# A change to a kernel

A Trainium2 kernel in raw Bass. Each change is traced through the code before it is run; then its result is given, and at the end why.

## The inputs

From the reference program:

~~~python
kernel_name = 'mk_macaron_d2_jaxref_r8_5d2359'
~~~

The reference program's inputs, by name, type and shape:

~~~text
L0_attn_hidden_states: float32 [4, 1024, 128]
L0_attn_W_in: float32 [512, 128]
L0_attn_conv_w1: float32 [256, 4]
L0_attn_conv_b1: float32 [256]
L0_attn_conv_w2: float32 [256, 4]
L0_attn_conv_b2: float32 [256]
L0_attn_conv_gates: float32 [2]
L0_attn_W_x: float32 [96, 256]
L0_attn_W_dt: float32 [256, 64]
L0_attn_b_dt: float32 [256]
L0_attn_A_log: float32 [256, 16]
L0_attn_D_param: float32 [256]
L0_attn_W_out: float32 [128, 256]
L0_ffn_W_r: float32 [128, 128]
L0_ffn_W_k: float32 [128, 128]
L0_ffn_W_v: float32 [128, 128]
L0_ffn_mu_r: float32 [128]
L0_ffn_mu_k: float32 [128]
L1_attn_gamma: float32 [128]
L1_attn_w_qkv: float32 [3072, 128]
L1_attn_w_out: float32 [128, 1024]
L1_ffn_router_w: float32 [8, 128]
L1_ffn_w1: float32 [8, 512, 128]
L1_ffn_b1: float32 [8, 512]
L1_ffn_w2: float32 [8, 128, 512]
L1_ffn_b2: float32 [8, 128]
~~~

## The kernel

This version passes the check below. Parts that the changes do not touch are left out, as marked.

~~~python
from contextlib import ExitStack
import numpy as np
import concourse.bass as bass
from concourse import mybir
F32 = mybir.dt.float32
F32R = mybir.dt.float32r
BF16 = mybir.dt.bfloat16
I32 = mybir.dt.int32
U32 = mybir.dt.uint32
ALU = mybir.AluOpType
ACT = mybir.ActivationFunctionType
AX = mybir.AxisListType
P = 128
B, L, D = 4, 1024, 128
NT = B * L // P
TB = L // P
CH = 512
HALVES = L // CH
HALO = 6
LN_EPS = 1e-5
NB = 2
NS = 16
R = 64
BC = 2 * NS
# ... lines 25 to 32 left out
class Scope:
# ... lines 34 to 42 left out
    def sb(self, name, shape, dt=F32):
        return self.stack.enter_context(self.nc.sbuf_tensor(f"{self.tag}_{name}", shape, dt))
    def ps(self, name, shape, dt=F32):
        return self.stack.enter_context(self.nc.psum_tensor(f"{self.tag}_{name}", shape, dt))
    def sem(self, name):
        handle = self.nc.alloc_semaphore(f"{self.tag}_{name}")
        self.sems.append(handle)
        return handle
# ... lines 51 to 79 left out
def layernorm_phase(nc, g, tag, keep_tokens=False, rms_gamma=None):
    with Scope(nc, tag) as s:
# ... lines 82 to 103 left out
        def _(dve):
# ... lines 105 to 109 left out
            dve.tensor_tensor(diff, stats[:, :, 1], stats[:, :, 4], ALU.subtract).then_inc(chain, 1)
            dve.tensor_tensor(total, stats[:, :, 1], stats[:, :, 4], ALU.add).then_inc(chain, 1)
            dve.tensor_tensor(m2, stats[:, :, 2], stats[:, :, 5], ALU.add).then_inc(chain, 1)
# ... lines 113 to 115 left out
            dve.tensor_scalar(m2, m2, 1.0 / D, 0.0 if rms_gamma is not None else LN_EPS, ALU.mult, ALU.add)\
               .then_inc(chain, 1)
            dve.wait_ge(chain, 6)
            if rms_gamma is None:
                dve.scalar_tensor_tensor(out=var, in0=diff, scalar=0.25, in1=m2, op0=ALU.mult, op1=ALU.add)\
                   .then_inc(var_ready, 1)
            else:
                dve.scalar_tensor_tensor(out=lengths, in0=diff, scalar=0.25, in1=m2, op0=ALU.mult, op1=ALU.add)\
                   .then_inc(lengths_ready, 1)
                dve.wait_ge(lengths_ready, 1)
                dve.tensor_scalar(var, lengths, LN_EPS, None, ALU.add).then_inc(var_ready, 1)
# ... lines 127 to 142 left out
            with dve.Fori(0, B // 2) as pair:
                for c in range(SLOTS):
# ... lines 145 to 147 left out
                    for j in range(3):
                        t = pair * 2 * TB + (c * 4 + j)
                        last = dve.tensor_scalar(stage[:, c, j, :], g.x[:, t, :], mean[:, bass.ds(t, 1)],
                                                 rstd[:, bass.ds(t, 1)], ALU.subtract, ALU.mult)
# ... lines 152 to 162 left out
        def _(act):
            act.sem_inc(psT_free, SLOTS)
# ... lines 165 to 168 left out
            def normalise(pair, c):
                if keep_tokens:
                    act.wait_ge(rows_kept[c], 16 * pair + 16)
                    act.sem_inc(waited, 1)
# ... lines 173 to 175 left out
            def take(pair, c):
                act.wait_ge(transposed, SLOTS * pair + c + 1)
                act.sem_inc(waited, 1)
                h = c % HALVES
                out = g.xnT[:, 2 * pair + c // HALVES, HALO + h * CH:HALO + (h + 1) * CH]
                if rms_gamma is None:
                    act.activation(out, psT[:, c, :], ACT.Copy).then_inc(psT_free, 1)
# ... lines 183 to 190 left out
        if keep_tokens:
            @block.sync
            def _(sp):
                for c in range(SLOTS):
                    sp.sem_inc(rows_kept[c], 16)
                with sp.Fori(0, B // 2) as pair:
                    for c in range(SLOTS):
                        sp.wait_ge(staged, SLOTS * pair + c + 1)
                        sp.wait_ge(staged_too, SLOTS * pair + c + 1)
                        rows = bass.ds(pair * 2 * L + c * CH, CH)
                        sp.dma_start(g.token_rows[rows, :].rearrange("(j p) c -> p j c", p=P), stage[:, c, :, :])\
                            .then_inc(rows_kept[c], 16)
                for c in range(SLOTS):
                    sp.wait_ge(rows_kept[c], 16 * (B // 2 + 1))
def ffn_phase(nc, g, tag):
# ... lines 206 to 211 stand in the diff
        gate = s.sb("gate", [P, HALVES, CH])
        prod = s.sb("prod", [P, HALVES, CH])
        ps_r = s.ps("ps_r", [P, HALVES, CH])
        ps_k = s.ps("ps_k", [P, HALVES, CH])
        ps_v = s.ps("ps_v", [P, HALVES, CH])
        ps_t = s.ps("ps_t", [P, HALVES, CH])
        consts = s.sem("consts")
        waited = s.sem("waited")
        part_ready = s.sem("part_ready")
        mix_ready = s.sem("mix_ready")
        r_ready = s.sem("r_ready")
        k_ready = s.sem("k_ready")
        gate_ready = s.sem("gate_ready")
# ... lines 225 to 229 left out
        added = s.sem("added")
        block = s.block()
        PARTS = 2 * HALVES
        def sequence(b):
            return b if isinstance(b, int) else b % B
        @block.scalar
        def _(act):
            def parts(b):
                for h in range(HALVES):
                    for k in range(2):
                        act.wait_ge(mix_ready, PARTS * b + 2 * h + k + 1)
                        act.sem_inc(waited, 1)
# ... lines 242 to 247 stand in the diff
                    act.wait_ge(r_ready, HALVES * b + h + 1)
                    act.wait_ge(prod_ready, HALVES * b + h + 1)
                    act.activation(gate[:, h, :], ps_r[:, h, :], ACT.Sigmoid).then_inc(gate_ready, 1)
                    act.wait_ge(k_ready, HALVES * b + h + 1)
                    act.wait_ge(v_ready, HALVES * b + h + 1)
                    act.activation(relu[:, h, :], ps_k[:, h, :], ACT.Relu).then_inc(relu_ready, 1)
                    act.wait_ge(relu_ready, HALVES * b + h + 1)
                    act.activation(relu[:, h, :], relu[:, h, :], ACT.Square).then_inc(square_ready, 1)
                parts(b + 1)
        @block.tensor
        def _(pe):
            def project(b):
# ... lines 260 to 269 left out
            pe.sem_inc(v_ready, HALVES)
# ... lines 271 to 284 left out
        def _(dve):
            def mix(b):
                for h in range(HALVES):
                    for k in range(2):
# ... lines 289 to 292 left out
                        dve.scalar_tensor_tensor(out=mixed[:, h, k, :], in0=g.xnT[:, sequence(b), lo:lo + CH],
                                                 scalar=one_minus[:, k:k + 1], in1=part[:, h, k, :],
                                                 op0=ALU.mult, op1=ALU.add).then_inc(mix_ready, 1)
            dve.wait_ge(g.loaded, g.LOADED)
            dve.tensor_scalar(one_minus[:, :], mu[:, :], -1.0, 1.0, ALU.mult, ALU.add).then_inc(consts, 1)
            dve.wait_ge(consts, 1)
            dve.sem_inc(mix_ready, PARTS)
            dve.sem_inc(prod_ready, HALVES)
            dve.sem_inc(added, HALVES)
            mix(0)
            with dve.Fori(0, B) as b:
# ... lines 304 to 307 left out
                    dve.tensor_tensor(prod[:, h, :], gate[:, h, :], ps_v[:, h, :], ALU.mult).then_inc(prod_ready, 1)
                for h in range(HALVES):
                    dve.wait_ge(back, HALVES * b + h + 1)
                    x = g.x[:, bass.ds(b * TB + h * 4, 4), :]
                    dve.scalar_tensor_tensor(out=x, in0=ps_t[:, h, :].rearrange("p (j c) -> p j c", j=4), scalar=0.5,
                                             in1=x, op0=ALU.mult, op1=ALU.add).then_inc(added, 1)
def mamba_phase(nc, g, A):
    with Scope(nc, "mamba") as s_:
        xc = s_.sb("xc", [P, 2, NB, L])
        zs = s_.sb("zs", [P, 2, NB, L])
        delta = s_.sb("delta", [P, 2, NB, L])
        u = s_.sb("u", [P, 2, NB, L])
# ... lines 320 to 343 stand in the diff
        taps_hi = s_.sem("taps_hi")
        x_hi = s_.sem("x_hi")
        x_lo = s_.sem("x_lo")
        waited = s_.sem("waited")
        gate_exp = s_.sem("gate_exp")
        consts = s_.sem("consts")
        neg_a_ready = s_.sem("neg_a_ready")
        taps_lo = s_.sem("taps_lo")
        pick_steps = s_.sem("pick_steps")
        conv_ready = s_.sem("conv_ready")
        silu_ready = s_.sem("silu_ready")
        xc_part = s_.sem("xc_part")
# ... lines 356 to 359 left out
        low_copied = s_.sem("low_copied")
        bc_split = s_.sem("bc_split")
        bc_rest_ready = s_.sem("bc_rest_ready")
        bc_ready = s_.sem("bc_ready")
        dt_ready = s_.sem("dt_ready")
        v_ready = s_.sem("v_ready")
        mag_ready = s_.sem("mag_ready")
        ex_ready = s_.sem("ex_ready")
        ln_ready = s_.sem("ln_ready")
        delta_steps = s_.sem("delta_steps")
        delta_ready = s_.sem("delta_ready")
        u_ready = s_.sem("u_ready")
        b_spread = s_.sem("b_spread")
        c_spread = s_.sem("c_spread")
        c_copied = s_.sem("c_copied")
        decay_ready = s_.sem("decay_ready")
# ... lines 376 to 382 stand in the diff
        added = s_.sem("added")
        block = s_.block()
        C00, C01, Z0, LB0, DT0 = ("C", 0, 0), ("C", 0, 1), ("Z", 0, 0), ("LB", 0, 0), ("DT", 0, 0)
        C10, C11, Z1, LB1, DT1 = ("C", 1, 0), ("C", 1, 1), ("Z", 1, 0), ("LB", 1, 0), ("DT", 1, 0)
        jobs = {0: C00, 1: C01, 3: Z0, 4: LB0, 6: DT0, 7: C10, 8: C11, 9: Z1, 10: LB1, 11: DT1}
        OUT = 2
        SPLIT = 12
        AHEAD = 4
        first_jobs = [(C00, 0), (C01, 4), (C10, 2), (LB0, 6), (C11, 0), (DT0, 4), (LB1, 6), (DT1, 2), (Z0, 0), (Z1, 4)]
        def cols(h):
            return slice(h * CH, (h + 1) * CH)
        def flat(two_banks):
# ... lines 395 to 397 left out
        def there(b):
            return not isinstance(b, int) or b < B
        def run(eng, first, prepare, state_step):
# ... lines 401 to 404 left out
            def both(turn):
                for k in range(2):
                    for n in range(AHEAD, NS + AHEAD):
                        state_step(2 * turn + k + n // NS, (k + n // NS) % 2, n % NS, True)
# ... lines 409 to 412 left out
        def _(pool):
            def make_u(b, p, h):
                pool.wait_ge(xc_ready, 4 * b + 2 * h + 4)
                pool.wait_ge(delta_ready, 2 * b + h + 2)
                if not first_of_all(b):
                    pool.wait_ge(projected, b)
                pool.tensor_tensor(u[:, p, :, cols(h)], delta[:, p, :, cols(h)], xc[:, p, :, cols(h)], ALU.mult)\
                    .then_inc(u_ready, 1)
            def first():
                pool.memset(pick[:, :], 0.0).then_inc(pick_steps, 1)
                for part in range(3):
                    pool.wait_ge(pick_steps, 1 + part)
                    pool.affine_select(out=pick[:, :], in_=pick[:, :], compare_op=ALU.not_equal, fill=1.0,
# ... lines 426 to 442 stand in the diff
            run(pool, first, prepare, state_step)
        @block.scalar
        def _(act):
            def first():
                act.wait_ge(g.loaded, g.LOADED)
                split(0)
                for blk in range(NB):
                    act.wait_ge(taps_made, blk + 1)
# ... lines 451 to 457 stand in the diff
                    act.sem_inc(waited, 1)
                act.activation(xn[:, 0, :], g.xnT[:, b % B, :], ACT.Copy).then_inc(x_hi, 1)
            def job(b, p, kind, h, blk, at=0):
                half = 2 * b + h
                if kind == "C":
                    act.wait_ge(xc_ready, 2 * half + blk + 1)
                    if not first_of_all(b):
                        act.wait_ge(y_part, 2 * b)
                    for k, to in enumerate((xc[:, p, blk, cols(h)], silu[:, blk, :])):
                        act.wait_ge(conv_ready, 4 * half + 2 * blk + k + 1)
                        last = act.activation(to, bank[:, at + k, :], ACT.Silu, bias=g.conv_b[:, blk, k:k + 1])
                    last.then_inc(silu_ready, 1)
                elif kind == "Z":
                    act.wait_ge(z_ready, half + 1)
                    if not first_of_all(b):
                        act.wait_ge(y_ready, 2 * b)
# ... lines 474 to 487 stand in the diff
                    for k in range(NB):
                        last = act.activation(v[:, k, :], bank[:, at + k, :], ACT.Identity, bias=g.b_dt[:, k:k + 1])
                    last.then_inc(v_ready, 1)
                    act.wait_ge(v_ready, half + 1)
                    act.activation(ex[:, :, :], v[:, :, :], ACT.Abs).then_inc(mag_ready, 1)
                    act.wait_ge(mag_ready, half + 1)
                    act.activation(ex[:, :, :], ex[:, :, :], ACT.Exp, scale=-1.0).then_inc(ex_ready, 1)
                    act.wait_ge(ex_ready, half + 1)
                    act.activation(ln[:, :, :], ex[:, :, :], ACT.Ln, bias=1.0).then_inc(ln_ready, 1)
            def decay_and_c(b, p, n):
                N = NS * b + n
                if n == 0:
                    act.wait_ge(delta_ready, 2 * b + 2 + 1)
                for blk in range(NB):
                    if not (isinstance(b, int) and N < 2):
                        act.wait_ge(scanned, NB * N + blk + 1 - NB)
                    act.activation(decay[:, n % 2, blk, :], delta[:, p, blk, :], ACT.Exp,
                                   scale=g.neg_a[:, blk, n:n + 1]).then_inc(decay_ready, 1)
                act.wait_ge(c_spread, N + 1)
                act.wait_ge(read_ready, NB * N + 2)
                act.activation(c_all[:, n % 2, :], flat(bank[:, TOP:TOP + 2, :]), ACT.Copy).then_inc(c_copied, 1)
            def prepare():
                for (kind, h, blk), at in first_jobs:
                    job(0, 0, kind, h, blk, at)
                    if kind == "LB":
                        job(0, 0, "LB2", h, blk)
                act.wait_ge(neg_a_ready, 1)
                decay_and_c(0, 0, 0)
                split(1)
            def state_step(b, p, n, prev):
                if there(b + (n + 1) // NS):
                    decay_and_c(b + (n + 1) // NS, (p + (n + 1) // NS) % 2, (n + 1) % NS)
                if n == SPLIT and there(b + 2):
                    split(b + 2)
                if not there(b + 1):
                    return
                for at, (kind, h, blk) in jobs.items():
                    if at + 1 == n:
                        job(b + 1, 1 - p, kind, h, blk)
                    if kind == "LB" and at + 2 == n:
# ... lines 528 to 530 left out
        def _(dve):
            def rest(b):
                dve.wait_ge(x_hi, b + 1)
                dve.tensor_tensor(xn[:, 1, :], g.xnT[:, b % B, :], xn[:, 0, :].bitcast(F32),
                                  ALU.subtract).then_inc(x_lo, 1)
            def first():
                dve.wait_ge(g.loaded, g.LOADED)
                for blk in range(NB):
                    w = g.w_in[:, None, blk * P:(blk + 1) * P].to_broadcast([P, 2 * KW, P])
                    dve.tensor_tensor(decay[:, 0, blk, :].rearrange("p (k c) -> p k c", c=P),
                                      g.taps_in[:, blk, :].rearrange("p (k c) -> p k c", c=P), w, ALU.mult)\
                        .then_inc(taps_made, 1)
                for blk in range(NB):
                    dve.wait_ge(taps_hi, blk + 1)
                    dve.tensor_tensor(taps[1][:, blk, :, :], decay[:, 0, blk, :].rearrange("p (k c) -> p k c", c=P),
                                      taps[0][:, blk, :, :].bitcast(F32), ALU.subtract).then_inc(taps_lo, 1)
                    if blk == 0:
# ... lines 548 to 554 stand in the diff
                dve.sem_inc(scanned, NB)
                dve.sem_inc(xc_ready, 2)
                dve.sem_inc(delta_ready, 1)
                dve.sem_inc(bc_ready, 1)
                dve.sem_inc(y_part, NB)
                dve.sem_inc(y_ready, 2 * NB)
            def job(b, p, kind, h, blk, at=0):
                half = 2 * b + h
                if kind == "C":
                    dve.wait_ge(silu_ready, 2 * half + blk + 1)
                    dve.tensor_scalar(xc[:, p, blk, cols(h)], xc[:, p, blk, cols(h)], gates[:, 0:1], None, ALU.mult)\
                        .then_inc(xc_part, 1)
                    dve.wait_ge(xc_part, 2 * half + blk + 1)
                    dve.scalar_tensor_tensor(out=xc[:, p, blk, cols(h)], in0=silu[:, blk, :], scalar=gates[:, 1:2],
# ... lines 569 to 580 stand in the diff
                    dve.wait_ge(ex_ready, half + 1)
                    dve.tensor_scalar(low_bits[:, :, :], ex[:, :, :], 1.0, -1.0, ALU.add, ALU.add).then_inc(delta_steps, 1)
                    dve.wait_ge(delta_steps, c + 1)
                    dve.tensor_tensor(low_bits[:, :, :], ex[:, :, :], low_bits[:, :, :], ALU.subtract)\
                        .then_inc(delta_steps, 1)
                    dve.wait_ge(ln_ready, half + 1)
                    dve.wait_ge(delta_steps, c + 2)
                    dve.tensor_tensor(low_bits[:, :, :], ln[:, :, :], low_bits[:, :, :], ALU.add).then_inc(delta_steps, 1)
                    dve.wait_ge(delta_steps, c + 3)
                    dve.scalar_tensor_tensor(out=delta[:, p, :, cols(h)], in0=v[:, :, :], scalar=0.0,
                                             in1=low_bits[:, :, :], op0=ALU.max, op1=ALU.add).then_inc(delta_ready, 1)
            def prepare():
                for (kind, h, blk), at in first_jobs:
                    job(0, 0, kind, h, blk, at)
                    if kind == "LB":
                        job(0, 0, "LB2", h, blk)
                rest(1)
            def state_step(b, p, n, prev):
                N = NS * b + n
                blocks = range(NB if there(b) else 0)
                if n == 0 and there(b):
                    dve.wait_ge(u_ready, 2 * b + 2)
                for blk in blocks:
                    dve.wait_ge(b_spread, N + 1)
                    dve.wait_ge(scanned, NB * N + blk + 1)
                    dve.tensor_tensor(drive[:, blk, :], u[:, p, blk, :], flat(bank[:, TOP:TOP + 2, :]), ALU.mult)\
                        .then_inc(driven, 1)
                for blk in blocks:
                    dve.wait_ge(decay_ready, NB * N + blk + 1)
                    dve.wait_ge(driven, NB * N + blk + 1)
                    dve.wait_ge(read_ready, NB * N + blk + 3)
                    dve.tensor_tensor_scan(state[:, blk, :], decay[:, n % 2, blk, :], drive[:, blk, :], 0.0,
# ... lines 613 to 619 stand in the diff
                                                 in1=flat(bank[:, 4 + 2 * blk:6 + 2 * blk, :]),
                                                 op0=ALU.mult, op1=ALU.add).then_inc(y_part, 1)
                if prev and n == 1:
                    for blk in range(NB):
                        dve.wait_ge(y_part, NB * b + blk + 1)
                        dve.wait_ge(zs_ready, 2 * b)
                        dve.tensor_tensor(u[:, 1 - p, blk, :], u[:, 1 - p, blk, :], zs[:, 1 - p, blk, :], ALU.mult)\
                            .then_inc(y_ready, 1)
                for at, (kind, h, blk) in jobs.items():
                    if not there(b + 1):
                        break
                    if at + (1 if kind == "LB" else 2) == n:
                        job(b + 1, 1 - p, kind, h, blk)
                    if kind == "LB" and at + 2 == n:
                        job(b + 1, 1 - p, "LB2", h, blk)
                if n == SPLIT and there(b + 2):
                    rest(b + 2)
                if prev and n == OUT:
                    dve.wait_ge(projected, b + 1)
                    xb = g.x[:, bass.ds((b - 1) * TB, TB), :]
                    dve.tensor_tensor(xb, xb, bank[:, 0:2, :].rearrange("p k (j c) -> p (k j) c", c=D), ALU.add)\
                        .then_inc(added, 1)
            run(dve, first, prepare, state_step)
        @block.tensor
# ... lines 644 to 650 stand in the diff
                if kind == "C" and blk == 0 and h == 0 and isinstance(b, int) and b == 1:
                    pe.wait_ge(zs_ready, 2)
                elif kind == "C" and blk == 0:
                    pe.wait_ge(v_ready, half)
                elif kind == "C":
                    pe.wait_ge(silu_ready, 2 * half + 1)
                elif kind == "Z":
                    pe.wait_ge(silu_ready, 2 * half + 2)
                    if prev and h == 0:
                        pe.wait_ge(added, b - 1)
                elif kind == "LB":
                    pe.wait_ge(zs_ready, half + 1)
                else:
                    pe.wait_ge(bc_rest_ready, half + 1)
                    pe.wait_ge(bc_split, 4 * half + 2)
            def job(b, p, kind, h, blk, at=0):
                half = 2 * b + h
                seq = b % B
                if kind == "C":
                    if h == 0 and blk == 0:
                        pe.wait_ge(x_lo, b + 1)
                    for k in range(2):
                        for tap in range(KW):
                            lo = HALO + h * CH - (k + 1) * (KW - 1 - tap)
                            for m, (w, x) in enumerate(((taps[0], 0), (taps[0], 1), (taps[1], 0))):
                                last = pe.matmul(bank[:, at + k, :], w[:, blk, k * KW + tap, :], xn[:, x, lo:lo + CH],
                                                 start=(tap == 0 and m == 0), stop=(tap == KW - 1 and m == 2))
                        last.then_inc(conv_ready, 1)
                elif kind == "Z":
                    for k in range(NB):
                        last = pe.matmul(bank[:, at + k, :], g.w_in[:, (NB + k) * P:(NB + k + 1) * P],
                                         g.xnT[:, seq, HALO + h * CH:HALO + (h + 1) * CH], start=True, stop=True)
                    last.then_inc(z_ready, 1)
                elif kind == "LB":
                    pe.wait_ge(xc_ready, 2 * half + 4)
                    for k in range(NB):
                        pe.matmul(bank[0:R, at, :], g.w_x[:, k, 0:R], xc[:, p, k, cols(h)],
                                  start=(k == 0), stop=(k == NB - 1))
                    for k in range(NB):
                        last = pe.matmul(bank[0:3 * BC, at + 1, :], g.w_x[:, k, R:R + 3 * BC], xc[:, p, k, cols(h)],
                                         start=(k == 0), stop=(k == NB - 1))
                    last.then_inc(low_ready, 1)
# ... lines 693 to 699 stand in the diff
                for h in range(HALVES):
                    last = pe.matmul(bank[:, TOP + h, :], pick[:, row:row + 1].to_broadcast([3 * BC, P]), bc[:, p, cols(h)], start=True, stop=True)
                last.then_inc(to, 1)
            def spread_c(b, p, n):
                if n == 0:
                    pe.wait_ge(bc_ready, 2 * b + 2 + 1)
                spread(p, NS + n, c_spread)
            def spread_b(b, p, n):
                pe.wait_ge(c_copied, NS * b + n + 1)
                spread(p, n, b_spread)
            def prepare():
                taken = {C11: (silu_ready, 1), DT0: (silu_ready, 2), LB1: (bc_rest_ready, 1), DT1: (silu_ready, 3),
                         Z0: (silu_ready, 4), Z1: (v_ready, 1)}
                for which, at in first_jobs:
# ... lines 714 to 716 left out
                        pe.wait_ge(*taken[which])
                    if which == LB1:
                        pe.wait_ge(bc_split, 2)
                    job(0, 0, *which, at=at)
                pe.wait_ge(v_ready, 2)
                spread_c(0, 0, 0)
                spread_b(0, 0, 0)
            def state_step(b, p, n, prev):
                N = NS * b + n
                ahead = (b + (n + 1) // NS, (p + (n + 1) // NS) % 2, (n + 1) % NS)
                if there(ahead[0]):
                    pe.wait_ge(driven, NB * N + NB)
                    spread_c(*ahead)
# ... lines 730 to 743 stand in the diff
                    job(b + 1, 1 - p, *jobs[n])
                if prev and n == OUT:
                    pe.wait_ge(y_ready, NB * b + 2 * NB)
                    if there(b + 1):
                        pe.wait_ge(silu_ready, 4 * (b + 1) + 2)
                    else:
                        pe.wait_ge(v_ready, 2 * B)
                        pe.wait_ge(added, b - 1)
                    for t in range(TB):
                        for blk in range(NB):
                            last = pe.matmul(bank[:, t // 4, (t % 4) * P:(t % 4 + 1) * P],
                                             u[:, 1 - p, blk, t * P:(t + 1) * P],
# ... lines 756 to 765 left out
def moe_route_phase(nc, g, tag):
    with Scope(nc, tag) as s:
# ... lines 768 to 778 left out
        before = s.sb("before", [P, P], BF16)
# ... lines 780 to 867 left out
        def _(act):
            act.wait_ge(shifted, 1)
            act.activation(score[:, :, :], prob[:, :, :], ACT.Exp).then_inc(exp_ready, 1)
            for T in range(0, 2 * NT, GROUP):
                act.wait_ge(in_tile_ready, T // GROUP + 1)
                act.activation(lane_part[:, T:T + GROUP, :], in_tile[:, T:T + GROUP, :], ACT.Copy,
                               scale=choice_lane[:, :]).then_inc(lane_part_ready, 1)
        @block.vector
        def _(dve):
# ... lines 877 to 884 left out
            dve.tensor_tensor(prob[:, :, :], logits, spread(top), ALU.subtract).then_inc(shifted, 1)
            dve.wait_ge(exp_ready, 1)
            then(dve.tensor_reduce(denom[:, :], score[:, :, :], AX.X, ALU.add))
            then(dve.reciprocal(denom[:, :], denom[:, :]))
            then(dve.tensor_tensor(prob[:, :, :], score[:, :, :], spread(denom), ALU.mult))
            for chosen, p in ((first, p1), (second, p2)):
# ... lines 891 to 896 left out
                if chosen is first:
                    then(dve.scalar_tensor_tensor(out=prob[:, :, :], in0=chosen[:, :, :], scalar=-2.0,
                                                  in1=prob[:, :, :], op0=ALU.mult, op1=ALU.add))
            then(dve.tensor_tensor(both[:, :, :], first[:, :, :], second[:, :, :], ALU.add))
            dve.tensor_copy(both16[:, :], both[:, :, :].rearrange("p t e -> p (t e)")).then_inc(choice_ready, 1)
            then(dve.tensor_tensor(denom[:, :], p1[:, :], p2[:, :], ALU.add))
            then(dve.tensor_scalar(denom[:, :], denom[:, :], 1e-9, None, ALU.add))
# ... lines 904 to 909 left out
            for e in range(E):
                dve.tensor_tensor_scan(until[:, :, e], ones_col[:, :], total[:, :, e], 0.0, ALU.mult, ALU.add)\
# ... lines 912 to 914 left out
            then(dve.tensor_scalar(tiles[:, :], until[:, NT - 1, :], float(P - 1), None, ALU.add))
# ... lines 916 to 918 left out
            then(dve.tensor_tensor_scan(tiles_until[:, :], ones_col[:, 0:E], tiles[:, :], 0.0, ALU.mult, ALU.add))
            then(dve.tensor_tensor(base[:, :], tiles_until[:, :], tiles[:, :], ALU.subtract))
            then(dve.tensor_tensor(until[:, :, :], until[:, :, :], total[:, :, :], ALU.subtract))
            then(dve.tensor_tensor(until[:, :, :], until[:, :, :],
                                   ps_before[:, 0:NT * E].rearrange("p (t e) -> p t e", e=E), ALU.add))
            then(dve.scalar_tensor_tensor(out=place[:, :, :], in0=base[:, None, :].to_broadcast([P, NT, E]),
                                          scalar=float(P), in1=until[:, :, :], op0=ALU.mult, op1=ALU.add))
            for k, chosen in enumerate((first, second)):
                then(dve.tensor_tensor(total[:, :, :], chosen[:, :, :], place[:, :, :], ALU.mult))
                then(dve.tensor_reduce(row_f[:, k, :], total[:, :, :], AX.X, ALU.add))
# ... lines 929 to 950 left out
            then(dve.tensor_reduce(owner[:, :], tile_no[:, :, :], AX.X, ALU.add))
            then(dve.tensor_scalar(owner[:, :], owner[:, :], -1.0, None, ALU.add))
            then(dve.tensor_copy(g.owner[:, :], owner[:, :]))
            dve.wait_ge(list_found, 1)
            then(dve.tensor_scalar(found[:, :], ps_list[:, 0:MT], -1.0, None, ALU.add))
            dve.tensor_scalar(none[:, :], found[:, :], 0.0, float(4 * B * L), ALU.is_lt, ALU.mult).then_inc(chain, 1)
# ... lines 957 to 959 left out
            dve.tensor_tensor(found[:, :], found[:, :], none[:, :], ALU.add).then_inc(chain, 1)
# ... lines 961 to 964 left out
            then(dve.tensor_scalar(g.source[:, :], source_i[:, :].bitcast(U32), B * L - 1, None, ALU.bitwise_and))
def moe_expert_phase(nc, g, tag):
    with Scope(nc, tag) as s:
# ... lines 968 to 997 left out
        def _(pool):
# ... lines 999 to 1007 left out
            for n in range(MT):
# ... lines 1009 to 1011 left out
                pool.indirect_dma_start(
                    out=g.expert_rows[:, :], out_offset=bass.IndirectOffsetOnAxis(ap=g.target[:, n:n + 1], axis=0),
                    in_=ys[:, n % YSLOTS, :], in_offset=None, bounds_check=2 * B * L - 1, oob_is_err=False)\
# ... lines 1015 to 1018 left out
        def _(pe):
            pe.sem_inc(up_ready, 2)
            pe.sem_inc(down_ready, 2)
# ... lines 1022 to 1047 left out
        def _(act):
            act.sem_inc(xT_ready, 2)
            act.sem_inc(hT_ready, 2)
            def step(n, r, known):
                if on(known, 0):
                    act.wait_ge(x_turned, n + 1)
                    act.wait_ge(up_ready, n + 1)
                    act.activation(xT[:, r % 2, :], ps_x[:, r % 2, 0:P], ACT.Copy).then_inc(xT_ready, 1)
# ... lines 1056 to 1065 left out
        def _(dve):
            dve.sem_inc(y_ready, 2)
            def step(n, r, known):
# ... lines 1069 to 1075 left out
                if on(known, 2):
# ... lines 1077 to 1081 left out
                    elif known - 2 >= YSLOTS:
                        dve.wait_ge(y_out[k], 16 * ((known - 2) // YSLOTS))
                    dve.tensor_tensor(ys[:, k, :], ps_y[:, r % 2, 0:D], g.b2[:, bass.ds(e * D, D)], ALU.add)\
                        .then_inc(y_ready, 1)
            steps(dve, step)
def moe_combine_phase(nc, g, tag):
    with Scope(nc, tag) as s:
# ... lines 1089 to 1101 left out
        def _(dve):
            for q in range(NT // GROUP):
                dve.wait_ge(fetched[q], 16 * 2)
                for k in range(2):
                    for t in range(q * GROUP, (q + 1) * GROUP):
                        if k == 1:
                            dve.wait_ge(half_added, t + 1)
                        last = dve.scalar_tensor_tensor(out=g.x[:, t, :], in0=rows[:, k, t, :],
                                                        scalar=g.weight[:, k, t:t + 1], in1=g.x[:, t, :],
                                                        op0=ALU.mult, op1=ALU.add)
                        if k == 0:
                            last.then_inc(half_added, 1)
def attention_phase(nc, g, A):
# ... lines 1115 to 1118 left out
    at = sorted(projections)
    before = {s: at[n - 1] for n, s in enumerate(at)}
# ... lines 1121 to 1125 left out
    with Scope(nc, "attn") as s_:
        xk = s_.sb("xk", [P, 2, 2, L], F32R)
        xs = s_.sb("xs", [P, 2, L], F32R)
# ... lines 1129 to 1131 left out
        y = s_.sb("y", [P, 2, 2, L], F32R)
        v = s_.sb("v", [P, 2, TB, 2 * D])
        probs = s_.sb("probs", [P, 2, L])
        pT = s_.sb("pT", [P, 2, L])
# ... lines 1136 to 1140 left out
        ps_s = s_.ps("ps_s", [P, 2, L])
# ... lines 1142 to 1170 left out
        def _(pool):
# ... lines 1172 to 1178 left out
            def stage_x(b, slot):
                x = g.xnT[:, b, HALO:HALO + L]
                pool.wait_ge(v_ready, V_CHUNKS * PAIRS * b + 1)
                pool.sem_inc(waited, 1)
                pool.tensor_copy(xk[:, slot, 0, :], x).then_inc(x_hi, 1)
                pool.wait_ge(x_hi, b + 1)
                pool.sem_inc(waited, 1)
                pool.tensor_tensor(xk[:, slot, 1, :], x, xk[:, slot, 0, :].bitcast(F32), ALU.subtract)\
                    .then_inc(x_lo, 1)
                pool.wait_ge(x_lo, b + 1)
                pool.sem_inc(waited, 1)
                pool.tensor_copy(xs[:, :, :], xk[:, slot, :, :]).then_inc(x_staged, 1)
            def stage_m(head, h, slot):
                pool.wait_ge(y_ready, 2 * head + 2)
                pool.sem_inc(waited, 1)
# ... lines 1194 to 1202 left out
        def _(pe):
# ... lines 1204 to 1252 left out
            pe.sem_inc(v_ready, 1)
            pe.sem_inc(y_ready, 4)
            pe.sem_inc(pv_ready, 2)
            pe.wait_ge(g.late_loaded, g.LATE_LOADED)
            for h in range(H):
                at = slice((h % 4) * D, (h % 4 + 1) * D)
                w = slice(h * D, (h + 1) * D)
                pe.matmul(ps_s[:, 0, (h // 4) * CH:(h // 4 + 1) * CH][:, at], g.w_qkv[:, 0, w], g.w_qkv[:, 1, w],
                          start=True, stop=True)
                last = pe.matmul(ps_s[:, 1, (h // 4) * CH:(h // 4 + 1) * CH][:, at], g.w_qkv[:, 2, w], g.w_o[:, w],
# ... lines 1263 to 1278 left out
            with pe.Fori(0, B * PAIRS) as G:
                for s in range(STEPS):
# ... lines 1281 to 1285 left out
                    if s in projections:
                        kind, ahead, c = projections[s]
# ... lines 1288 to 1292 left out
                        if kind == "y":
                            project_y(G + ahead // 2, c, 2 * G + ahead, ahead % 2)
# ... lines 1295 to 1298 left out
        def _(act):
            def take_y(c, head, slot):
                act.wait_ge(y_ready, 2 * head + c + 1 + 4)
                act.activation(y[:, slot, 0, c * CH:(c + 1) * CH], ps_p[:, :], ACT.Copy).then_inc(y_hi, 1)
            def take_v(G, c):
                act.wait_ge(v_ready, V_CHUNKS * G + c + 1 + 1)
                act.sem_inc(waited, 1)
                act.activation(v[:, G % 2, 2 * c:2 * c + 2, :].rearrange("p t c -> p (t c)"), ps_p[:, :], ACT.Copy)\
                    .then_inc(v_copied, 1)
            def exponentials(G, s):
# ... lines 1309 to 1312 left out
                act.activation(probs[:, s % 2, 0:n], ps_s[:, s % 2, 0:n], ACT.Exp, bias=neg_max[:, s % 2:s % 2 + 1],
                               accum_out=row_sum[:, s % 4:s % 4 + 1]).then_inc(probs_ready, 1)
            act.sem_inc(probs_ready, 2)
            act.wait_ge(folded, 1)
            act.activation(m_all[:, 0, :], ps_s[:, 0, :], ACT.Copy, scale=DH ** -0.5).then_inc(fold_hi, 1)
            act.activation(n_all[:, 0, :], ps_s[:, 1, :], ACT.Copy).then_inc(fold_hi, 1)
# ... lines 1319 to 1324 left out
            with act.Fori(0, B * PAIRS) as G:
                for s in range(STEPS):
                    act.wait_ge(turned, UNITS * G + upto[s])
                    exponentials(G + (s + 2) // STEPS, (s + 2) % STEPS)
                    if s in projections:
                        kind, ahead, c = projections[s]
                        if kind == "y":
                            take_y(c, 2 * G + ahead, ahead % 2)
# ... lines 1333 to 1335 left out
        def _(dve):
            def rest_of_y(c, head, slot):
                dve.wait_ge(y_hi, 2 * head + c + 1)
                dve.tensor_tensor(y[:, slot, 1, c * CH:(c + 1) * CH], ps_p[:, :],
                                  y[:, slot, 0, c * CH:(c + 1) * CH].bitcast(F32), ALU.subtract).then_inc(y_lo, 1)
# ... lines 1341 to 1344 left out
            def add(G, s):
# ... lines 1346 to 1349 left out
                dve.scalar_tensor_tensor(out=x, in0=ps_o[:, 0:D], scalar=inv_sum[:, s % 2:s % 2 + 1], in1=x,
                                         op0=ALU.mult, op1=ALU.add).then_inc(added, 1)
            dve.sem_inc(pT_copied, 2)
            dve.sem_inc(added, 2)
            for k, (to, scale) in enumerate(((m_all, DH ** -0.5), (n_all, 1.0))):
                dve.wait_ge(fold_hi, k + 1)
                dve.scalar_tensor_tensor(out=to[:, 1, :], in0=ps_s[:, k, :], scalar=scale, in1=to[:, 0, :].bitcast(F32),
                                         op0=ALU.mult, op1=ALU.subtract).then_inc(fold_lo, 1)
# ... lines 1358 to 1361 left out
            with dve.Fori(0, B * PAIRS) as G:
                for s in range(STEPS):
# ... lines 1364 to 1374 left out
                    if s > 0:
                        add(G, s - 1)
                    if s in projections and projections[s][0] == "y":
                        _, ahead, c = projections[s]
                        rest_of_y(c, 2 * G + ahead, ahead % 2)
                add(G, STEPS - 1)
# ... lines 1381 to 1395 left out
def program(nc, A, out):
    _ = 0
    with ExitStack() as stack:
        g = Shared()
        g.x = stack.enter_context(nc.sbuf_tensor("x", [P, NT, D], F32))
        g.xnT = stack.enter_context(nc.sbuf_tensor("xnT", [P, B, HALO + L], F32))
        g.ident = stack.enter_context(nc.sbuf_tensor("ident", [P, P], F32))
        g.w_ffn = stack.enter_context(nc.sbuf_tensor("w_ffn", [P, 3, D], F32))
        g.mu = stack.enter_context(nc.sbuf_tensor("mu", [P, 2], F32))
        g.w_in = stack.enter_context(nc.sbuf_tensor("w_in", [P, 2 * NB * P], F32))
        g.w_x = stack.enter_context(nc.sbuf_tensor("w_x", [P, NB, R + 3 * BC], F32))
        g.w_dt = stack.enter_context(nc.sbuf_tensor("w_dt", [R, NB * P], F32))
# ... lines 1408 to 1412 left out
        g.a_log = stack.enter_context(nc.sbuf_tensor("a_log", [P, NB, NS], F32))
        g.neg_a = stack.enter_context(nc.sbuf_tensor("neg_a", [P, NB, NS], F32))
        g.gates = stack.enter_context(nc.sbuf_tensor("gates", [P, 2], F32))
        g.weights = [(g.w_ffn[:, :, :], "w_ffn"), (g.mu[:, :], "mu"), (g.w_in[:, :], "w_in"), (g.w_x[:, :, :], "w_x"),
                     (g.w_dt[:, :], "w_dt"), (g.w_out[:, :, :], "w_out"), (g.taps_in[:, :, :], "taps"),
                     (g.conv_b[:, :, :], "conv_b"), (g.b_dt[:, :], "b_dt"), (g.d_param[:, :], "d_param"),
                     (g.a_log[:, :, :], "a_log"), (g.gates[:, :], "gates")]
        g.loaded = stack.enter_context(nc.semaphore("loaded"))
        g.LOADED = 16 * len(g.weights)
        g.token_rows = nc.dram_tensor("token_rows", (B * L, D), F32, kind="Internal").ap()
        g.expert_rows = nc.dram_tensor("expert_rows", (2 * B * L, D), F32, kind="Internal").ap()
# ... lines 1424 to 1465 left out
def laid_out(i):
# ... lines 1467 to 1472 left out
    return {
        "hidden": np.ascontiguousarray(np.asarray(i["L0_attn_hidden_states"]).reshape(B * L, D)),
        "w_ffn": np.stack([t(i["L0_ffn_W_r"]), t(i["L0_ffn_W_k"]), t(i["L0_ffn_W_v"])], axis=1),
        "mu": np.stack([np.asarray(i["L0_ffn_mu_r"]), np.asarray(i["L0_ffn_mu_k"])], axis=1),
        "w_in": t(i["L0_attn_W_in"]),
        "w_x": blocks(np.concatenate([w_x[:, :R]] + 3 * [w_x[:, R:]], axis=1)),
        "w_dt": t(i["L0_attn_W_dt"]),
# ... lines 1480 to 1485 left out
        "a_log": blocks(i["L0_attn_A_log"]),
# ... lines 1487 to 1496 left out
def kernel(**inputs):
# ... lines 1498 to 1505 left out
    out = nc.dram_tensor("out_x", (B, L, D), F32, kind="ExternalOutput").ap()
# ... lines 1507 to 1509 left out
~~~

## The check

Each version is built for the chip and then run in the instruction-level simulator with its race detector on. The run must end, and the outputs must be finite and agree with the reference within bounds. A version can fail by a data race, a semaphore race, a deadlock, NaN or inf, wrong values, a read of memory that it has not written, or a refusal by the build. The simulator fills memory that was never written with NaN and refuses most reads of bytes that still belong to an earlier tile.

## Change 1, to the kernel above

~~~diff
--- before.py
+++ after.py
@@ -206,6 +206,7 @@
     with Scope(nc, tag) as s:
         w, mu = g.w_ffn, g.mu
         one_minus = s.sb("one_minus", [P, 2])
+        table = s.sb("table", [P, 1])
         part = s.sb("part", [P, HALVES, 2, CH])
         mixed = s.sb("mixed", [P, HALVES, 2, CH])
         relu = s.sb("relu", [P, HALVES, CH])
@@ -242,6 +243,7 @@
                         act.activation(part[:, h, k, :], g.xnT[:, sequence(b), HALO + h * CH:HALO + (h + 1) * CH],
                                        ACT.Identity, scale=mu[:, k:k + 1]).then_inc(part_ready, 1)
             act.wait_ge(g.loaded, g.LOADED)
+            act.activation(table[:, :], mu[:, 0:1], ACT.Sigmoid)
             parts(0)
             with act.Fori(0, B) as b:
                 for h in range(HALVES):
@@ -320,24 +322,23 @@
         bc = s_.sb("bc", [3 * BC, 2, L], BF16)
         xn = s_.sb("xn", [P, 2, HALO + L], F32R)
         silu = s_.sb("silu", [P, NB, CH])
-        low = s_.sb("low", [R, CH])
         bc_hi = s_.sb("bc_hi", [3 * BC, CH], BF16)
-        bc_rest = s_.sb("bc_rest", [3 * BC, CH])
         bc_mid = s_.sb("bc_mid", [3 * BC, CH], BF16)
         v = s_.sb("v", [P, NB, CH])
         ex = s_.sb("ex", [P, NB, CH])
         ln = s_.sb("ln", [P, NB, CH])
+        low = ln[0:R, 0, :]
         low_bits = s_.sb("low_bits", [P, NB, CH])
         decay = s_.sb("decay", [P, 2, NB, L])
         drive = s_.sb("drive", [P, NB, L])
         state = s_.sb("state", [P, NB, L])
         c_all = s_.sb("c_all", [P, 2, L])
         read = g.taps_in
+        odd_read = s_.sb("odd_read", [P, L])
         pick = s_.sb("pick", [3 * BC, BC], BF16)
         taps = [s_.sb(f"taps{part}", [P, NB, 2 * KW, P], F32R) for part in ("_hi", "_lo")]
         gates = s_.sb("gates", [P, 2])
         gsum = s_.sb("gsum", [P, 1])
-        neg_a = s_.sb("neg_a", [P, NB, NS])
         bank = s_.ps("bank", [P, 8, CH])
         TOP = 2
         taps_made = s_.sem("taps_made")
@@ -376,7 +377,8 @@
         driven = s_.sem("driven")
         scanned = s_.sem("scanned")
         read_ready = s_.sem("read_ready")
-        summed = s_.sem("summed")
+        paired = s_.sem("paired")
+        summed = [s_.sem(f"summed{blk}") for blk in range(NB)]
         y_part = s_.sem("y_part")
         y_ready = s_.sem("y_ready")
         projected = s_.sem("projected")
@@ -426,17 +428,28 @@
                                        base=-BC * part, pattern=[[-1, BC]], channel_multiplier=1)\
                         .then_inc(pick_steps, 1)
                 pool.sem_inc(read_ready, 2 * NB)
+                pool.sem_inc(paired, 1)
             def prepare():
                 for h in range(HALVES):
                     make_u(0, 0, h)
             def state_step(b, p, n, prev):
                 N = NS * b + n
+                pairs = NS // 2 * b + n // 2
                 for blk in range(NB if there(b) else 0):
                     pool.wait_ge(c_copied, N + 1)
                     pool.wait_ge(scanned, NB * N + blk + 1 + NB)
-                    pool.wait_ge(summed, NB * N + blk + 1)
-                    pool.tensor_tensor(read[:, blk, :], state[:, blk, :], c_all[:, n % 2, :], ALU.mult)\
-                        .then_inc(read_ready, 1)
+                    to = read[:, blk, :]
+                    if blk > 0:
+                        pool.wait_ge(summed[blk], N + 1)
+                    elif n % 2 == 0:
+                        pool.wait_ge(summed[0], pairs + 1)
+                    else:
+                        to = odd_read[:, :]
+                        pool.wait_ge(paired, pairs + 1)
+                    pool.tensor_tensor(to, state[:, blk, :], c_all[:, n % 2, :], ALU.mult).then_inc(read_ready, 1)
+                if n % 2 == 1 and there(b):
+                    pool.wait_ge(read_ready, NB * N + NB + 4)
+                    pool.tensor_tensor(read[:, 0, :], read[:, 0, :], odd_read[:, :], ALU.add).then_inc(paired, 1)
                 for at, (kind, h, _blk) in jobs.items():
                     if kind == "DT" and at + 2 == n and there(b + 1):
                         make_u(b + 1, 1 - p, h)
@@ -451,7 +464,7 @@
                     act.activation(taps[0][:, blk, :, :], decay[:, 0, blk, :].rearrange("p (k c) -> p k c", c=P),
                                    ACT.Copy).then_inc(taps_hi, 1)
                 act.activation(gates[:, :], g.gates[:, :], ACT.Exp, accum_out=gsum[:, :]).then_inc(gate_exp, 1)
-                act.activation(neg_a[:, :, :], g.a_log[:, :, :], ACT.Exp).then_inc(gate_exp, 1)
+                act.activation(g.neg_a[:, :, :], g.a_log[:, :, :], ACT.Exp).then_inc(gate_exp, 1)
             def split(b):
                 if not first_of_all(b):
                     act.wait_ge(conv_ready, 8 * b)
@@ -474,14 +487,15 @@
                     act.activation(zs[:, p, :, cols(h)], bank[:, at:at + 2, :], ACT.Silu).then_inc(zs_ready, 1)
                 elif kind == "LB":
                     act.wait_ge(low_ready, half + 1)
-                    act.activation(low[:, :], bank[0:R, at, :], ACT.Copy).then_inc(low_copied, 1)
+                    act.wait_ge(delta_ready, half + 1)
+                    act.activation(low, bank[0:R, at, :], ACT.Copy).then_inc(low_copied, 1)
                     act.activation(bc_hi[:, :], bank[0:3 * BC, at + 1, :], ACT.Copy).then_inc(bc_split, 1)
                     act.activation(bc[0:BC, p, cols(h)], bank[0:BC, at + 1, :], ACT.Copy).then_inc(bc_split, 1)
                 elif kind == "LB2":
                     act.wait_ge(bc_rest_ready, half + 1)
                     act.wait_ge(bc_ready, half + 1)
-                    act.activation(bc_mid[2 * BC:3 * BC, :], bc_rest[2 * BC:3 * BC, :], ACT.Copy).then_inc(bc_split, 1)
-                    act.activation(bc[BC:2 * BC, p, cols(h)], bc_rest[BC:2 * BC, :], ACT.Copy).then_inc(bc_split, 1)
+                    act.activation(bc_mid[2 * BC:3 * BC, :], low_bits[2 * BC:3 * BC, 0, :], ACT.Copy).then_inc(bc_split, 1)
+                    act.activation(bc[BC:2 * BC, p, cols(h)], low_bits[BC:2 * BC, 0, :], ACT.Copy).then_inc(bc_split, 1)
                 else:
                     act.wait_ge(dt_ready, half + 1)
                     act.wait_ge(delta_ready, half + 1)
@@ -548,7 +562,7 @@
                         rest(0)
                 dve.wait_ge(gate_exp, 2)
                 dve.reciprocal(gsum[:, :], gsum[:, :]).then_inc(consts, 1)
-                dve.tensor_scalar(g.neg_a[:, :, :], neg_a[:, :, :], -1.0, None, ALU.mult).then_inc(neg_a_ready, 1)
+                dve.tensor_scalar(g.neg_a[:, :, :], g.neg_a[:, :, :], -1.0, None, ALU.mult).then_inc(neg_a_ready, 1)
                 dve.wait_ge(consts, 1)
                 dve.tensor_scalar(gates[:, :], gates[:, :], gsum[:, :], None, ALU.mult).then_inc(consts, 1)
                 dve.wait_ge(consts, 2)
@@ -569,12 +583,13 @@
                                              in1=xc[:, p, blk, cols(h)], op0=ALU.mult, op1=ALU.add).then_inc(xc_ready, 1)
                 elif kind == "LB":
                     dve.wait_ge(bc_split, 4 * half + 1)
-                    dve.tensor_tensor(bc_rest[BC:2 * BC, :], bank[BC:2 * BC, at + 1, :], bc_hi[BC:2 * BC, :], ALU.subtract)
-                    dve.tensor_tensor(bc_rest[2 * BC:3 * BC, :], bank[2 * BC:3 * BC, at + 1, :], bc_hi[2 * BC:3 * BC, :],
+                    dve.wait_ge(delta_ready, half + 1)
+                    dve.tensor_tensor(low_bits[BC:2 * BC, 0, :], bank[BC:2 * BC, at + 1, :], bc_hi[BC:2 * BC, :], ALU.subtract)
+                    dve.tensor_tensor(low_bits[2 * BC:3 * BC, 0, :], bank[2 * BC:3 * BC, at + 1, :], bc_hi[2 * BC:3 * BC, :],
                                       ALU.subtract).then_inc(bc_rest_ready, 1)
                 elif kind == "LB2":
                     dve.wait_ge(bc_split, 4 * half + 4)
-                    dve.tensor_tensor(bc[2 * BC:3 * BC, p, cols(h)], bc_rest[2 * BC:3 * BC, :],
+                    dve.tensor_tensor(bc[2 * BC:3 * BC, p, cols(h)], low_bits[2 * BC:3 * BC, 0, :],
                                       bc_mid[2 * BC:3 * BC, :], ALU.subtract).then_inc(bc_ready, 1)
                 elif kind == "DT":
                     c = 3 * half
@@ -613,7 +628,8 @@
                                            ALU.mult, ALU.add).then_inc(scanned, 1)
                 if prev and n == 0:
                     q = 1 - p
-                    dve.wait_ge(summed, NB * N + NB)
+                    dve.wait_ge(summed[0], NS // 2 * b + 1)
+                    dve.wait_ge(summed[1], NS * b + 1)
                     for blk in range(NB):
                         dve.scalar_tensor_tensor(out=u[:, q, blk, :], in0=xc[:, q, blk, :],
                                                  scalar=g.d_param[:, blk:blk + 1],
@@ -644,7 +660,8 @@
         def _(pe):
             def first():
                 pe.wait_ge(pick_steps, 4)
-                pe.sem_inc(summed, NB)
+                for blk in range(NB):
+                    pe.sem_inc(summed[blk], 1)
                 pe.sem_inc(projected, 1)
             def banks_free(b, kind, h, blk, prev):
                 half = 2 * b + h
@@ -693,7 +710,7 @@
                 else:
                     pe.wait_ge(low_copied, half + 1)
                     for k in range(NB):
-                        last = pe.matmul(bank[:, at + k, :], g.w_dt[:, k * P:(k + 1) * P], low[:, :],
+                        last = pe.matmul(bank[:, at + k, :], g.w_dt[:, k * P:(k + 1) * P], low,
                                          start=True, stop=True)
                     last.then_inc(dt_ready, 1)
             def spread(p, row, to):
@@ -730,14 +747,17 @@
                 m = (n - 1) % NS
                 if m == 0 and prev and there(b):
                     pe.wait_ge(y_part, NB * b + NB)
-                for blk in range(NB):
-                    if (prev or n > 0) and (there(b) or n == 0):
-                        pe.wait_ge(read_ready, NB * N + blk + 3)
+                for blk in (1, 0):
+                    if (prev or n > 0) and (there(b) or n == 0) and (blk == 1 or m % 2 == 1):
+                        if blk == 1:
+                            pe.wait_ge(read_ready, NB * N + 4)
+                        else:
+                            pe.wait_ge(paired, NS // 2 * b + n // 2 + 1)
                         for h in range(HALVES):
                             last = pe.matmul(bank[:, 4 + 2 * blk + h, :], g.ident[:, :], read[:, blk, cols(h)],
-                                             start=(m == 0), stop=(m == NS - 1))
-                        last.then_inc(summed, 1)
-                    if blk == 0 and there(ahead[0]):
+                                             start=(m < 2 - blk), stop=(m == NS - 1))
+                        last.then_inc(summed[blk], 1)
+                    if blk == 1 and there(ahead[0]):
                         spread_b(*ahead)
                 if n in jobs and there(b + 1):
                     banks_free(b + 1, *jobs[n], prev)
~~~

### Trace

1. Hunks in order.
 - FFN: new `table` [P,1]; one ACT Sigmoid before `parts(0)`.
 - Mamba allocations: `low` becomes `ln[0:R, 0, :]`; `bc_rest` and the local `neg_a` go; `odd_read` [P,L] is added.
 - Semaphores: `paired` is new; `summed` becomes two.
 - Pool `first`/`state_step`: block 0 products alternate between `read[:, 0]` and `odd_read`, and an add follows every odd step.
 - ACT: exp goes straight into `g.neg_a`; LB waits on `delta_ready`; LB2 reads `low_bits`.
 - DVE: negation in place; LB/LB2 use `low_bits[.., 0, :]`; the `n == 0` read waits on both `summed`.
 - PE: `summed` seeds, DT operand `low`, block order (1, 0), block 0 on odd `m` only, new `start`, `spread_b` after block 1.

2. `act.activation(table[:, :], mu[:, 0:1], ACT.Sigmoid)` follows `act.wait_ge(g.loaded, g.LOADED)`, so `mu` is present. Nobody reads `table`. It has no increment, but the following `parts(0)` activations on the same strict FIFO queue carry `part_ready`. Shapes are both [P,1]. Closed.

3. Space per partition in mamba: removed 2048 (`low`) + 2048 (`bc_rest`) + 128 (`neg_a`); added 4096 (`odd_read`). Net is 128 B less. FFN grows by 4 B before any rounding. Two more semaphores exist; the total cannot be formed.

4. `read_ready`: does it still count two per step? The seed is 4 and both branches end in `.then_inc(read_ready, 1)`; the add increments `paired` instead. After product N it is 2N+6. The add waits `NB * N + NB + 4` = 2N+6, so both block 0 products are complete first. PE block 1 at step N waits 2N+4, which is product N-1 complete. The `c_all` overwrite waits 2N+2, which is product N-2 complete. The scan's `NB*N+blk+3` still names product N-1 of that block. All agree.

5. `paired`: seed 1; pair j's add gives j+2.
 - Pool, N=1: waits 1, met by the seed, and writes `odd_read`. N=3: waits 2, so pair 0's add has finished reading `odd_read`. N=63: pairs=31, waits 32, met by pair 30.
 - PE at b=0, n=2: m=1, waits 2, pair 0. At b=1, n=0: m=15, waits 9, pair 7's value. At b=4, n=0: waits 33, pair 31's value.
 The even and odd products are on disjoint buffers and the add is elementwise on the same partitions, so no Q7 core reads another's partitions.

6. `summed[0]`: seed 1, then one per pair. Pool at N=0 waits 1; at N=2 waits 2, which PE gives at step 2 after reading `read[:, 0]`; at N=62 waits 32, pair 30's sum. Thus an even product cannot overwrite bytes that PE or the add still uses. `summed[1]`: seed 1; product N waits N+1, given by the sum of N-1 at PE step N. DVE at b=1, n=0 waits `summed[0]` 9 (eight pairs) and `summed[1]` 17 (sixteen products). At b=4 it waits 33 and 65. Exact.

7. Accumulation flags: block 1 starts at m<1, so m=0. Block 0 starts at m<2 and runs only for odd m, so m=1; both stop at m=15. Blocks are in banks 6,7 and 4,5, each `h` in its own bank, so a start in one does not clear another's bits. The first block 1 write of a sequence is at n=1 behind `y_part` `NB*b+NB`; at b=1 that is 4 = seed 2 plus both reads. Block 0's at n=2 comes later on the same queue. In the first sequence, could block 1 land on bank 6/7 while LB1's output is still read? Its product needs `c_copied` from ACT after all first jobs, and `scanned` from DVE after its first jobs. Closed.

8. Can moving `spread_b` close a cycle? PE step N: `driven` 2N+2, then `spread_c`, then product N-1 (block 1), then `spread_b` waiting `c_copied` N+2. ACT gets there with `scanned` up to 2N+2 (scan N-1), `c_spread` N+2, and `read_ready` 2N+4 (product N-1). None needs PE's block 0 sum of this step. Product N-1, block 0, needs at most a sum from PE step N-1. Then PE waits for pair (N/2)-1, whose add Pool issues after product N-1, before product N. DVE's scan N needs product N-1 only. At n=0 with `prev`, DVE's `summed` wait comes after its scans, and ACT has what it needs from scan N-1. For b=4 nothing is spread, and `n == 0` still sums. No cycle.

9. `low` in `ln`. Seed of `delta_ready` is 1; DT of half k makes it k+2. ACT LB waits `half + 1`, so DT of half-1 has read `ln` on DVE. PE's previous reading of `low` ended before `dt_ready`, which ACT's DT waited on. Does ACT's Ln destroy `low` while PE reads it? ACT's DT waits `dt_ready` `half + 1`, carried by the last DT matmul, and MATMULs complete in program order. Closed. The operand starts at partition 0, 64 rows, unit step, fp32 as before.
 Progress: in `first_jobs`, LB0 waits 1, seeded at the end of DVE's `first`, which needs only earlier ACT work; LB1 waits 2, and DT0 precedes it on every engine. In the loop, ACT reaches LB of h=1 at n=11 and DVE finishes DT of h=0 at n=8.

10. `bc_rest` in `low_bits`. DVE LB waits `delta_ready` `half + 1`, so the old final read is over. ACT's two LB2 reads wait `bc_rest_ready`; the first subtract has no increment, but the second follows it on the FIFO engine. DVE LB2 waits `bc_split` `4 * half + 4`, so ACT's reads have completed before LB2, and DT's write to `low_bits` is behind that. In the loop LB/LB2 for h=0 are n=5/6 and DT n=8; for h=1 they are 11/12 and 13; in `first_jobs` LB2 directly follows LB. No DT falls between LB and LB2. The remaining pair is LB2's DVE read before DT's DVE write. This is write-after-read on one queue; the Trainium skill's VectorE page warns about same-engine read-after-write but says the next unheld op may start earlier. The write streams behind the read in queue order, and DT additionally waits `ex_ready`, three dependent ACT operations after LB2's ACT work. Partitions start at 32 or 64 in every operand of each instruction, so no mixed quadrants arise.

11. `g.neg_a`: ACT writes exp with `gate_exp`; DVE waits `gate_exp` 2, negates in place at unit overlap of identical addresses, and increments `neg_a_ready`. `decay_and_c(0, 0, 0)` follows `act.wait_ge(neg_a_ready, 1)`. No reader sees the positive value.

12. Values: block 0 adds two fp32 products before the identity matmul; mathematically the same sum. Lines 756 to 765 are left out, so any use of `summed` there cannot be checked.

13. Weighing: every new count equals its producer's value at first, middle and last trips, and no cycle forms. The riskiest new access is the even product overwriting `read[:, 0, :]`, closed by `pool.wait_ge(summed[0], pairs + 1)`; next is LB2's read of `low_bits` before DT, closed by `bc_split` `4 * half + 4` and queue order. The forecast is a pass.

Verdict before the run: it passes the check (chance of passing: 87 in 100).

### Result

The version failed with a data race.

~~~text
RaceCondition: Single-core race (core 0)
WRITE(mamba_low_bits) without proper synchronization with prior op READ(mamba_low_bits) which is DVE instruction #194, but this WRITE is only synchronized with DVE instructions through #193.
Prior Instruction I-3115 : DVE TensorTensor wait:S[mamba_bc_split]>=8 out=[dt.bfloat16@mamba_bc_set+131584:[[2048, 32], [1, 512]]] in=[dt.float32@mamba_low_bits_set+65536:[[1024, 32], [1, 512]], dt.bfloat16@mamba_bc_mid_set+32768:[[512, 32], [1, 512]]] op=AluOpType.subtract  update:S[mamba_bc_ready]++1
Current Instruction I-3117 : DVE TensorScalarPtr wait:S[mamba_ex_ready]>=2 out=[dt.float32@mamba_low_bits_set:[[1024, 128], [1, 1024]]] in=[dt.float32@mamba_ex_set:[[1024, 128], [1, 1024]], 1, -1] op0=AluOpType.add reverse0=False op1=AluOpType.add reverse1=False apply_transpose=False is_tensor_scalar_addr=False is_scalar_tensor_tensor=False is_tensor_tensor_scan=False negate_second_output=False  update:S[mamba_delta_steps]++1
~~~

## Trying a fix

The message pairs two DVE accesses of `low_bits`. I-3115, waiting `bc_split` 8 = 4 * 1 + 4, is LB2 of half 1 and reads rows 64 to 95 of block 0; I-3117, waiting `ex_ready` 2, is the first DT write of half 1 over all rows. Change 1 moved LB2's operand from `bc_rest` into `low_bits`. In `first_jobs`, DT1 directly follows LB1 and its LB2. Step 10 saw this pair but took queue order as enough. `ex_ready` and `bc_split` cover ACT's work and the subtracts before LB2, not LB2's completion. DT must wait for `bc_ready`: seed 1, so LB2 of half k brings k + 2. Placing the wait in DT covers every half, in `first_jobs` and in the loop.

~~~diff
--- before.py
+++ after.py
@@ -595,4 +595,5 @@
                     c = 3 * half
                     dve.wait_ge(ex_ready, half + 1)
+                    dve.wait_ge(bc_ready, half + 2)
                     dve.tensor_scalar(low_bits[:, :, :], ex[:, :, :], 1.0, -1.0, ALU.add, ALU.add).then_inc(delta_steps, 1)
                     dve.wait_ge(delta_steps, c + 1)
~~~

The increment of LB2 itself now stands before DT's first write, so its read has completed. LB2 of the same half precedes DT on DVE everywhere: n = 6 before 8, n = 12 before 13, and in `first_jobs`. LB2 needs nothing from that DT, so no cycle forms, and no memory or count changes. What remains is a later fault, in the paired sums or in left-out lines, that the early stop hid; the recounted `paired` and `summed` values make that less likely. Chance of passing: 88 in 100.

The patched version passed the check.

The run confirms that order after LB2's own increment removes the race, and no other fault showed; the patched version was not run on a chip. The patch cures the missing order and keeps all of change 1. DT's first write now waits by semaphore until LB2 has completed. ACT's DT branch, ahead of its `ACT.Exp` job, could carry the wait too; that was not run. Change 1's hunks passed only together, so none is proven alone.

## Why change 1 failed

The rule, that queue order alone does not order a DVE read before a DVE overwrite such as these two, comes from the message. Before the change DT never wrote the tensor that LB2 reads, `bc_rest`.

The Trainium skill's VectorE page gives a model in which an instruction whose start quadrant differs from the last one's is held. LB2 starts at partition 64 and DT at 0, so DT would be held on trn2. By that model only the checker objects; not run.

The trace in hindsight. Step 10 went wrong. It found the exact pair, "LB2's DVE read before DT's DVE write", and closed it with "The write streams behind the read in queue order", which the checker does not accept as order. It also leaned on `ex_ready` coming "three dependent ACT operations after LB2's ACT work". That orders ACT's own reads only: ACT can finish them and run on while DVE's LB2 is still outstanding.

Tracing back from `ex_ready` 2 for any wait on `bc_ready` 3 would have shown none. Half 0 differs: C11 stands between LB0 and DT0, and its `dve.wait_ge(xc_part, ...)` waits for a later DVE instruction. In the loop, the scans' `driven` waits do likewise between n = 12 and n = 13. Only the `first_jobs` neighbours are exposed.

Step 10 used the partition starts only to dismiss mixed quadrants and missed the held rule, the one page argument that bears on the chip. In step 13 "closed by `bc_split` `4 * half + 4` and queue order" repeats the error. The recounted semaphore values in steps 4, 5 and 6 hold.

To carry over. When a scratch buffer is folded into another, check each old reader against each new overwriter, same-engine neighbours included: inside one block, where both are compute instructions, the overwriter needs a wait that leads back to the reader's own increment or to that of a later compute instruction or drain on the reader's engine, or, between same-engine neighbours, an explicit drain, since queue order and a wait on another engine's progress that leads back to none of these did not satisfy this checker.
